# A change to a kernel

A Trainium2 kernel in raw Bass. Each change is traced through the code before it is run; then its result is given, and at the end why.

## The inputs

From the reference program:

~~~python
kernel_name = 'mk_flamingo_gated_d1_seqx_r8_0f966a'
~~~

The reference program's inputs, by name, type and shape:

~~~text
x: float32 [8, 256, 128]
ctx_1024: float32 [8, 64, 128]
g_xattn: float32 [1]
g_ffn: float32 [1]
L0_xattn_Wq: float32 [128, 128]
L0_xattn_Wkv: float32 [128, 256]
L0_xattn_Wout: float32 [128, 128]
L0_xattn_bout: float32 [128]
L0_ffn_Wg: float32 [128, 8]
L0_ffn_bg: float32 [8]
L0_ffn_W1: float32 [8, 128, 512]
L0_ffn_W2: float32 [8, 128, 512]
L0_ffn_W3: float32 [8, 512, 128]
~~~

## The kernel

This version passes the check below. Parts that the changes do not touch are left out, as marked.

~~~python
import concourse.bass as bass
from concourse import mybir
from contextlib import ExitStack
def flamingo_gated_block(nc, x, ctx, g_xattn, g_ffn, wq, wk, wv, wout, bout, wg, bg, w1, w2, w3,
                         slots_dram, answers_dram, out):
    fp32, bf16 = mybir.dt.float32, mybir.dt.bfloat16
    i32, u32 = mybir.dt.int32, mybir.dt.uint32
    ALU = mybir.AluOpType
    ACT = mybir.ActivationFunctionType
    AX = mybir.AxisListType
    B, N, D = x.shape
    M = ctx.shape[1]
    HEADS, HD = 16, 8
    PAIRS = HEADS // 2
    UP = 4
    UNITS = 2 * B
    KEYS = M + N
    T = B * N
    TILES = T // 128
    GROUPS = ((0, 1), (1, 1), (2, 2), (4, 2), (6, 2))
    GROUP_OF = [g for g, (_, n) in enumerate(GROUPS) for _ in range(n)]
    STORES = B // 2
    E, _, H = w1.shape
    HC = H // 128
    TOPK = 2
    CAP = int(T / E * 1.25)
    SLOTS = E * CAP
    ST_TILES = (CAP + 127) // 128
    LAST = CAP - 128 * (ST_TILES - 1)
    SCALE = float(HD) ** -0.5
    QROW = 6 * HD
    KROWS = QROW + 1
    QPART = (0, 0, 0, 1, 1, 2)
    KPART = (0, 1, 2, 0, 1, 0)
    VB = 18
    VBLKS = 3 * PAIRS * 2
    VW = 32
    ROW = D + 2
    NEVER = 1 << 22
    MASKED = -1e30
    CLEAR = 5
    EPS = 1e-5
    es = ExitStack()
    with es:
        def sb(name, shape, dt=fp32):
            return es.enter_context(nc.sbuf_tensor(name, shape, dt))
        def sem(name):
            return es.enter_context(nc.semaphore(name))
        PS = es.enter_context(nc.psum_tensor("PS", [128, 8, 512], fp32))
# ... lines 50 to 93 left out
        idxf = sb("idxf", [128, 4])
        oh = sb("oh", [128, 4, E])
        lab = sb("lab", [128, 2, 2, E], bf16)
        run = sb("run", [128, 2, E], bf16)
        run1 = sb("run1", [128, E], bf16)
        d01 = sb("d01", [128, 2])
        e01 = sb("e01", [128, 2])
        s01 = sb("s01", [128, 2])
        ohp = sb("ohp", [128, 4, E])
        posk = sb("posk", [128, 4])
        over = sb("over", [128, 4])
        slotf = sb("slotf", [128, 4])
        dest = sb("dest", [128, 2, 4], u32)
        pace = sb("pace", [128, 2])
        ptf = pt[:, 1, :, :].rearrange("p b c -> p (b c)")
        hcat = ptf[:, 0:B * KEYS].rearrange("p (b k) -> p b k", k=KEYS)
        o = B * KEYS
        xn = [ptf[:, o + 2 * D * i:o + 2 * D * i + 2 * D].rearrange("p (t d) -> p t d", d=D) for i in range(2)]
        o += 4 * D
        ctxs = ptf[:, o:o + 4 * D].rearrange("p (t d) -> p t d", d=D)
        rq = [work[:, N * i:N * i + N] for i in range(3)]
        rk = [work[:, 3 * N + KEYS * i:3 * N + KEYS * i + KEYS] for i in range(3)]
        att = work[:, 0:4 * D].rearrange("p (a t d) -> p a t d", a=2, t=2)
        ots = work[:, 2 * N:4 * N].rearrange("p (a n) -> p a n", a=2)
        attT = work[:, 4 * N:5 * N]
        h2t = work[:, 5 * N:6 * N]
        def keys_of(r, g):
            b0, n = GROUPS[g]
            return kst[r, b0 * PAIRS * KEYS:(b0 + n) * PAIRS * KEYS].rearrange("p (g b k) -> p g b k", g=PAIRS, b=n)
        def queries_of(r, g):
            b0, n = GROUPS[g]
            return qst[r, b0 * PAIRS * N:(b0 + n) * PAIRS * N].rearrange("p (g b n) -> p g b n", g=PAIRS, b=n)
        kf = kst[:, :].bitcast(fp32)
        o = 0
        def room(n):
            nonlocal o
            o += n
            return kf[:, o - n:o]
        ex = room(E * ST_TILES * ROW).rearrange("p (e s c) -> p e s c", e=E, s=ST_TILES)
        xT = room(2 * CAP).rearrange("p (a c) -> p a c", a=2)
        gate = room(2 * CAP).rearrange("p (a c) -> p a c", a=2)
        hid = room(2 * HC * CAP).rearrange("p (a h c) -> p a h c", a=2, h=HC)
        yr = room(2 * ST_TILES * D).rearrange("p (a s d) -> p a s d", a=2, s=ST_TILES)
        yT = room(CAP)
        kpf = kp[:, :, :, :].rearrange("p a b c -> p (a b c)").bitcast(fp32)
        w1s = kpf[:, 0:2 * H].rearrange("p (a h) -> p a h", a=2)
        w2s = kpf[:, 2 * H:4 * H].rearrange("p (a h) -> p a h", a=2)
        w3s = kpf[:, 4 * H:6 * H].rearrange("p (a c d) -> p a c d", a=2, c=HC)
        def vblock(b, chunk, pair, par):
            v0 = ((b * 3 + chunk) * 2 * PAIRS + 2 * pair + par) * VB
            return vp[:, v0:v0 + VW]
        def vplaces(p0, p1, b, chunk, n):
            v = vp[p0:p1, (b * 3 + chunk) * 2 * PAIRS * VB:(b * 3 + chunk + n) * 2 * PAIRS * VB]
            return bass.AP(tensor=v.tensor, offset=v.offset,
                           ap=[v.ap[0], [2 * VB, n * PAIRS], [VB + HD + 1, 2], [1, HD]])
        def vones(p0, p1, b, chunk, par, n):
            v = vp[p0:p1, (b * 3 + chunk) * 2 * PAIRS * VB + par * VB + 9 * par + HD:
                   (b * 3 + chunk) * 2 * PAIRS * VB + par * VB + 9 * par + HD + 1]
            return bass.AP(tensor=v.tensor, offset=v.offset,
                           ap=[v.ap[0], [3 * 2 * PAIRS * VB, B - b], [2 * VB, n * PAIRS]])
        w_in = sem("w_in")
        x_in = [sem(f"x_in{g}") for g in range(len(GROUPS))]
        ctx_in = sem("ctx_in")
        small_in = sem("small_in")
        zeros_set = sem("zeros_set")
        vp_zeroed = sem("vp_zeroed")
        vp_set = sem("vp_set")
        fixed_in = [sem(f"fixed_in{g}") for g in range(len(GROUPS))]
        consts = sem("consts")
        cast = sem("cast")
        bias_scaled = sem("bias_scaled")
        bias_added = sem("bias_added")
        dram_zero = sem("dram_zero")
        stat = sem("stat")
        eps_added = sem("eps_added")
        rstd_ready = sem("rstd_ready")
        xn_ready = sem("xn_ready")
        ctxT_ready = sem("ctxT_ready")
        ctxT_done = sem("ctxT_done")
        tr_ready = sem("tr_ready")
        hT_ready = sem("hT_ready")
        q_ready = sem("q_ready")
        k_ready = sem("k_ready")
        v_ready = sem("v_ready")
        q1_done = sem("q1_done")
        k1_done = sem("k1_done")
        rq_done = sem("rq_done")
        rk_done = sem("rk_done")
        q2_done = sem("q2_done")
        k2_done = sem("k2_done")
        q3_done = sem("q3_done")
        k3_done = sem("k3_done")
        v_done = sem("v_done")
        stack_in = [sem(f"stack_in{g}") for g in range(len(GROUPS))]
        stack_pool = sem("stack_pool")
        s_ready = sem("s_ready")
        max_done = sem("max_done")
        mT_ready = sem("mT_ready")
        mrow_done = sem("mrow_done")
        m_in = [sem(f"m_in{i}") for i in range(2)]
        st_ready = sem("st_ready")
        exp_done = sem("exp_done")
        sel_done = sem("sel_done")
        pv_done = sem("pv_done")
        ot_done = sem("ot_done")
        oT_ready = sem("oT_ready")
        rec_done = sem("rec_done")
        att_done = sem("att_done")
        attT_ready = sem("attT_ready")
        attT_done = sem("attT_done")
        y_ready = sem("y_ready")
        x1_done = sem("x1_done")
        tanh_done = sem("tanh_done")
        h2_ready = sem("h2_ready")
        h2T_ready = sem("h2T_ready")
        h2T_done = sem("h2T_done")
        row1_done = sem("row1_done")
        lg_ready = sem("lg_ready")
        route = sem("route")
        lab_ready = sem("lab_ready")
        d01_ready = sem("d01_ready")
        e01_done = sem("e01_done")
        pos_ready = sem("pos_ready")
        wts_done = sem("wts_done")
        dest_ready = sem("dest_ready")
        halfway = sem("halfway")
        sent = [sem(f"sent{i}") for i in range(2)]
        wx_in = [sem(f"wx_in{i}") for i in range(2)]
        w3_in = [sem(f"w3_in{i}") for i in range(2)]
        ex_in = [sem(f"ex_in{e}") for e in range(E)]
        xT_ready = sem("xT_ready")
        xT_done = sem("xT_done")
        h_ready = sem("h_ready")
        gate_done = sem("gate_done")
        hid_done = sem("hid_done")
        yT_ready = sem("yT_ready")
        yT_done = sem("yT_done")
        yo_ready = sem("yo_ready")
        last_ready = sem("last_ready")
        yr_done = sem("yr_done")
        added = sem("added")
        stored = sem("stored")
        S_ROUTE = 7
        S_WTS = 5
        S_STAT = 2 * TILES
        N_CONSTS = 16
        EVERY, BATCHES = range(UNITS), range(B)
        SL = 16
        AT_S1 = -2 * SL
        AT_MAX = -2 * SL + 2
        AT_MT = -SL + 2
        AT_MROW = -SL + 3
        AT_S2 = 0
        AT_EXP = 1
        AT_SEL = (9, 17)
        AT_PV = tuple(SL + 5 + 2 * i for i in range(5))
        AT_OTS = SL + 15
        AT_OT = 2 * SL + 1
        AT_INV = 2 * SL + 3
        AT_NORM = 2 * SL + 4
        AT_ATTT = 2 * SL + 6
        AT_ATTC = 2 * SL + 8
        AT_PROJ = 2 * SL + 10
        AT_X1 = 2 * SL + 12
        AT_STAT = (2 * SL + 13, 2 * SL + 15)
        AT_RSTD = 2 * SL + 15
        AT_TOK = 3 * SL + 2
        AT_H2T = 3 * SL + 6
        AT_H2C = 3 * SL + 8
        AT_LG = 3 * SL + 10
        AT_TOP = (3 * SL + 12, 3 * SL + 13, 3 * SL + 15, 4 * SL, 4 * SL + 1, 4 * SL + 3, 4 * SL + 5, 4 * SL + 6)
        AT_E01 = 4 * SL + 4
        AT_POS = 4 * SL + 13
        AT_DEST = (4 * SL + 8, 4 * SL + 15, 5 * SL, 5 * SL + 1, 5 * SL + 2)
        AT_SENT = (5 * SL + 4, 5 * SL + 6, 5 * SL + 12, 5 * SL + 20)
        LATE = B - 2
        LATE_TOP = tuple(3 * SL + 12 + i // 2 for i in range(8))
        LATE_E01 = 3 * SL + 14
        LATE_POS = 3 * SL + 15
        LATE_DEST = (3 * SL + 15, 4 * SL, 4 * SL + 1, 4 * SL + 1, 4 * SL + 2)
        LATE_SENT = ((4 * SL + 3, 4 * SL + 4, 4 * SL + 20, 4 * SL + 21), (4 * SL + 3, 4 * SL + 4, 4 * SL + 5, 4 * SL + 6))
        def due(tick, slot, at):
            n = SL * tick + slot - at
            return n // SL if n % SL == 0 else None
        def batch_due(tick, slot, at, late_at=None):
            U = due(tick, slot, at)
            if U in EVERY and U % 2 and (late_at is None or U // 2 < LATE):
                return U // 2
            if late_at is not None:
                U = due(tick, slot, late_at)
                if U in EVERY and U % 2 and U // 2 >= LATE:
                    return U // 2
            return None
        O = PS[:, 6, 0:N]
        MT = PS[0:2 * UP, 6, N:2 * N]
        OT = PS[:, 7, 0:N].rearrange("p (t j c) -> p t j c", t=2, j=UP)
        MISC = PS[:, 7, N:2 * N]
        LOGITS = PS[:, 7, 0:2 * E].rearrange("p (t e) -> p t e", e=E)
        POS = PS[:, 7, 2 * E:4 * E].rearrange("p (t e) -> p t e", e=E)
        POS_LATE = PS[:, 0, 0:2 * E].rearrange("p (t e) -> p t e", e=E)
        PT_COLS = ((64, 320, 0), (320, 512, 64), (0, 64, 192))
        def positions_at(b):
            return POS_LATE if b >= LATE else POS
        def place(U):
            b = U // 2
            return GROUP_OF[b], b - GROUPS[GROUP_OF[b]][0], UP * (U % 2)
        block = es.enter_context(nc.Block())
        def load_q(eng, g, par, r, landed):
            row = 64 * par + HD * r
            b0, n = GROUPS[g]
            eng.wait_ge((q1_done, q2_done, q3_done)[QPART[r]], b0 + n)
            eng.dma_start(queries_of(slice(row, row + HD), g).rearrange("p g b n -> p g (b n)"),
                          qp[64 * par:64 * par + 64, QPART[r], b0:b0 + n, :].rearrange("p b n -> p (b n)")
                          ).then_inc(landed, 16)
        def load_k(eng, g, par, r, landed):
            row = 64 * par + HD * r
            b0, n = GROUPS[g]
            eng.wait_ge((k1_done, k2_done, k3_done)[KPART[r]], b0 + n)
            eng.dma_start(keys_of(slice(row, row + HD), g).rearrange("p g b k -> p g (b k)"),
                          kp[64 * par:64 * par + 64, KPART[r], b0:b0 + n, :].rearrange("p b k -> p (b k)")
                          ).then_inc(landed, 16)
        def load_part(eng, load, parts_, g, part, landed):
            for r in range(6):
                if parts_[r] == part:
                    load(eng, g, 0, r, landed)
                    load(eng, g, 1, r, landed)
        def load_quarter(eng, g, quarter):
            load, parts_ = ((load_q, QPART), (load_k, KPART))[quarter // 2]
            for part in ((0,), (1, 2))[quarter % 2]:
                load_part(eng, load, parts_, g, part, stack_in[g])
        def stacked(eng, g):
            eng.wait_ge(stack_in[g], 16 * (24 if g else 16))
            if g == 0:
                eng.wait_ge(stack_pool, 16 * 8)
        @block.sync
        def _(sp):
            def load_tokens(g):
                b0, n = GROUPS[g]
                sp.dma_start(xs[:, 2 * b0:2 * (b0 + n), :], x_tiles(x)[:, 2 * b0:2 * (b0 + n), :]).then_inc(x_in[g], 16)
            load_tokens(0)
            for w, s in ((wq, wqs), (wk, wks)):
                sp.dma_start(s[:, :], w).then_inc(w_in, 16)
            load_tokens(1)
            load_tokens(3)
            load_tokens(4)
            for s, w in ((gx, g_xattn.partition_broadcast(128)), (gf, g_ffn.partition_broadcast(128)), (wgs, wg),
                         (bg2[:, 0, :], bg.partition_broadcast(128)), (bg2[:, 1, :], bg.partition_broadcast(128)),
                         (wos, wout), (bb, bout.partition_broadcast(128))):
                sp.dma_start(s[:, :], w).then_inc(small_in, 16)
            def load_minus(g):
                b0, n = GROUPS[g]
                for par in range(2):
                    mn = minus[:, :]
                    sp.dma_start(kst[64 * par + QROW:64 * par + KROWS, b0 * PAIRS * KEYS:(b0 + n) * PAIRS * KEYS]
                                 .rearrange("p (a k) -> p a k", a=n),
                                 bass.AP(tensor=mn.tensor, offset=mn.offset,
                                         ap=[mn.ap[0], [0, n], [1, PAIRS * KEYS]])).then_inc(fixed_in[g], 16)
            sp.wait_ge(consts, 4)
            load_minus(0)
            load_part(sp, load_q, QPART, 0, 0, stack_in[0])
            load_part(sp, load_k, KPART, 0, 0, stack_in[0])
            load_minus(1)
            load_part(sp, load_q, QPART, 0, 2, stack_in[0])
            load_part(sp, load_k, KPART, 0, 2, stack_in[0])
            load_quarter(sp, 1, 0)
            load_quarter(sp, 1, 2)
            load_minus(2)
            def load_maxima(U):
                gp, i, g0 = place(U)
                sp.wait_ge(mrow_done, U + 1)
                for par in range(2):
                    row = 64 * par + QROW
                    sp.dma_start(queries_of(slice(row, row + 1), gp)[:, g0:g0 + UP, i, :],
                                 mrow[UP * par:UP * par + UP, U % 2, :]).then_inc(m_in[U % 2], 16)
            def load_expert(e):
                if e >= 2:
                    sp.wait_ge(h_ready, HC * (e - 1))
                sp.dma_start(w1s[:, e % 2, :], w1[e]).then_inc(wx_in[e % 2], 16)
                sp.dma_start(w2s[:, e % 2, :], w2[e]).then_inc(wx_in[e % 2], 16)
                if e >= 2:
                    sp.wait_ge(yT_ready, e - 1)
                sp.dma_start(w3s[:, e % 2, :, :], w3[e].rearrange("(c p) d -> p c d", p=128)
                             ).then_inc(w3_in[e % 2], 16)
            def store_tokens(g):
                sp.wait_ge(x1_done, 2 * g + 2)
                sp.dma_start(x_tiles(out)[:, 4 * g:4 * g + 4, :], xs[:, 4 * g:4 * g + 4, :]).then_inc(stored, 16)
            load_quarter(sp, 2, 0)
            for tick in range(-1, UNITS):
                if tick + 1 < UNITS:
                    load_maxima(tick + 1)
                if tick < 1:
                    load_quarter(sp, 2, tick + 2)
                elif tick < 9:
                    load_quarter(sp, 3 + (tick - 1) // 4, (tick - 1) % 4)
                    if tick % 4 == 1:
                        load_minus(3 + (tick - 1) // 4)
                if tick == 9:
                    for g in range(len(GROUPS)):
                        stacked(sp, g)
                        sp.wait_ge(fixed_in[g], 32)
                    load_expert(0)
                    load_expert(1)
# ... lines 396 to 398 left out
            for i in range(2):
                sp.wait_ge(sent[i], 16 * 4 * B // 2)
            sp.wait_ge(st_ready, 2 * UP * UNITS)
            for e in range(E):
                r0 = e * CAP
# ... lines 404 to 413 left out
        def _(pool):
# ... lines 415 to 420 left out
            def rstd_of(g):
                b0, n = GROUPS[g]
                t0, t1 = 2 * b0, 2 * (b0 + n)
                pool.wait_ge(stat, 2 * t1)
                nc.gpsimd.tensor_scalar(veps[:, t0:t1], mv[:, t0:t1, 1], 1.0, EPS, ALU.mult, ALU.add
                                        ).then_inc(eps_added, 1)
                pool.wait_ge(eps_added, g + 1)
                nc.gpsimd.tensor_tensor(rstd[:, t0:t1], veps[:, t0:t1], half[:, 0:t1 - t0], ALU.pow
                                        ).then_inc(rstd_ready, 1)
            def third_parts(b):
                pool.wait_ge(q2_done, b + 1)
                nc.gpsimd.tensor_tensor(qp[:, 2, b, :], rq[b % 3], qp[:, 1, b, :], ALU.subtract).then_inc(q3_done, 1)
                pool.wait_ge(k2_done, b + 1)
                nc.gpsimd.tensor_tensor(kp[:, 2, b, :], rk[b % 3], kp[:, 1, b, :], ALU.subtract).then_inc(k3_done, 1)
# ... lines 435 to 477 left out
            def add_bias(b):
                if b == 0:
                    pool.wait_ge(bias_scaled, 1)
                    pool.wait_ge(xn_ready, B)
                bv = bb[:, :]
                xv = xs[:, 2 * b:2 * b + 2, :]
                nc.gpsimd.tensor_tensor(xv, xv, bass.AP(tensor=bv.tensor, offset=bv.offset,
                                                        ap=[bv.ap[0], [0, 2], [1, D]]), ALU.add
                                        ).then_inc(bias_added, 1)
            def clear_slots(n):
                if n == 0:
                    pool.wait_ge(consts, N_CONSTS)
                nc.gpsimd.dma_start(slots_dram.rearrange("(p n) c -> p n c", p=128)[:, CLEAR * n:CLEAR * n + CLEAR, :],
                                    blank[:, :, :]).then_inc(dram_zero, 16)
            def select(U, i):
                pool.wait_ge(exp_done, 2 * UP * U + UP * (i + 1))
                v = pt[:, U % 2, UP * i:UP * i + UP, :]
                last = v[:, :, 0:128].rearrange("p h (c q) -> p h c q", c=2)
                nc.gpsimd.affine_select(out=last, in_=last, compare_op=ALU.is_ge, fill=0.0, base=64,
                                        pattern=[[0, UP], [0, 2], [1, 64]], channel_multiplier=-1).then_inc(sel_done, 1)
                mid = v[:, :, 320:448]
                nc.gpsimd.affine_select(out=mid, in_=mid, compare_op=ALU.is_ge, fill=0.0, base=0,
                                        pattern=[[0, UP], [1, 128]], channel_multiplier=-1).then_inc(sel_done, 1)
            def norm_batch(b):
                pool.wait_ge(stat, S_STAT + 4 * (b + 1))
                nc.gpsimd.tensor_scalar(veps2[:, b % 2, :], mv2[:, b % 2, :, 1], 1.0, EPS, ALU.mult, ALU.add
                                        ).then_inc(eps_added, 1)
                pool.wait_ge(eps_added, len(GROUPS) + b + 1)
                nc.gpsimd.tensor_tensor(rstd2[:, b % 2, :], veps2[:, b % 2, :], half[:, 0:2], ALU.pow
                                        ).then_inc(rstd_ready, 1)
            def send_rows(b, n):
                k, t = n // 2, n % 2
                if n == 0:
                    if b == 0:
                        pool.wait_ge(dram_zero, 16 * (SLOTS // 128 // CLEAR))
                    pool.wait_ge(dest_ready, b + 1)
                    pool.wait_ge(row1_done, b + 1)
                nc.gpsimd.indirect_dma_start(
                    out=slots_dram, out_offset=bass.IndirectOffsetOnAxis(
                        ap=dest[:, b % 2, 2 * t + k:2 * t + k + 1], axis=0),
                    in_=rows[:, b, k, t, :], in_offset=None,
                    bounds_check=SLOTS - 1, oob_is_err=False).then_inc(sent[b % 2], 16)
            for tick in range(-1, UNITS + 7):
                for slot in range(SL):
                    if slot == 4 and tick + 1 in BATCHES:
# ... lines 523 to 552 left out
        def _(act):
# ... lines 554 to 566 left out
            def tokens_turned(b):
                act.wait_ge(tr_ready, b + 1)
                nc.scalar.copy(hcat[:, b, M:KEYS], PS[:, b % 2, 0:N]).then_inc(hT_ready, 1)
# ... lines 570 to 593 left out
            def maxima_row(U):
                act.wait_ge(mT_ready, U + 1)
                if U >= 2:
                    act.wait_ge(m_in[U % 2], 32 * (U // 2))
                nc.scalar.copy(mrow[:, U % 2, :], MT).then_inc(mrow_done, 1)
            def exponentials(U, h):
                n = 2 * UP * U + h
                if h == 0 and U >= 2:
                    act.wait_ge(pv_done, U - 1)
                act.wait_ge(st_ready, n + 1)
                nc.scalar.activation(pt[:, U % 2, h, :], PS[:, 4 + h % 2, :], ACT.Exp, scale=SCALE
                                     ).then_inc(exp_done, 1)
            def values_out(V):
                act.wait_ge(pv_done, V + 1)
                if V == 0:
                    act.wait_ge(q3_done, B)
                    act.wait_ge(k3_done, B)
                if V >= 2:
                    act.wait_ge(oT_ready, V - 1)
                nc.scalar.copy(ots[:, V % 2, :], O).then_inc(ot_done, 1)
            def attention_out(b):
                act.wait_ge(attT_ready, b + 1)
                if b >= 1:
                    act.wait_ge(y_ready, b)
                nc.scalar.copy(attT, MISC).then_inc(attT_done, 1)
            def tokens_turned_again(b):
                act.wait_ge(h2T_ready, b + 1)
                nc.scalar.copy(h2t, MISC).then_inc(h2T_done, 1)
                nc.scalar.copy(rows[:, b, 1, :, 0:D], rows[:, b, 0, :, 0:D]).then_inc(row1_done, 1)
            for tick in range(-1, UNITS + 7):
                for slot in range(SL):
                    for h in range(2 * UP):
                        if (U := due(tick, slot, AT_EXP + 4 * (h // 2) + h % 2)) in EVERY:
                            exponentials(U, h)
                    if (U := due(tick, slot, AT_MROW)) in EVERY:
                        maxima_row(U)
                        if U == 0:
# ... lines 631 to 642 left out
            def tokens_in(e):
                act.wait_ge(xT_ready, e + 1)
                if e >= 2:
                    act.wait_ge(h_ready, HC * (e - 1))
                nc.scalar.copy(xT[:, e % 2, :], PS[:, e % 2, 0:CAP]).then_inc(xT_done, 1)
            def answers_copied(e):
                act.wait_ge(yT_ready, e + 1)
                if e >= 1:
                    act.wait_ge(yo_ready, e)
                nc.scalar.copy(yT, PS[:, 6, 0:CAP]).then_inc(yT_done, 1)
# ... lines 653 to 665 left out
        def _(dve):
            nc.vector.memset(zeros[:, :], 0.0).then_inc(zeros_set, 1)
            nc.vector.memset(vp[:, 0:B // 2 * VBLKS * VB], 0.0).then_inc(vp_zeroed, 1)
            def stats_of(g):
                b0, n = GROUPS[g]
                t0, t1 = 2 * b0, 2 * (b0 + n)
                dve.wait_ge(x_in[g], 16)
                if g >= 1:
                    dve.wait_ge(stat, 2 * t0)
                for t in range(t0, t1):
                    nc.vector.bn_stats(stats[:, t - t0, :], xs[:, t, :]).then_inc(stat, 1)
                for t in range(t0, t1):
                    dve.wait_ge(stat, t0 + t + 1)
                    nc.vector.bn_aggr(mv[:, t, :], stats[:, t - t0, :]).then_inc(stat, 1)
            def norm_tokens(b):
                dve.wait_ge(rstd_ready, GROUP_OF[b] + 1)
                if b >= 2:
                    dve.wait_ge(tr_ready, b - 1)
                for i in range(2):
                    t = 2 * b + i
                    c = nc.vector.tensor_scalar(xn[b % 2][:, i, :], xs[:, t, :], mv[:, t, 0:1], rstd[:, t:t + 1],
                                                ALU.subtract, ALU.mult)
                c.then_inc(xn_ready, 1)
            def parts(b):
                dve.wait_ge(q1_done, b + 1)
                if b >= 3:
                    dve.wait_ge(q3_done, b - 2)
                nc.vector.tensor_tensor(rq[b % 3], PS[:, 2 + b % 2, 0:N], qp[:, 0, b, :], ALU.subtract
                                        ).then_inc(rq_done, 1)
                dve.wait_ge(k1_done, b + 1)
                if b >= 3:
                    dve.wait_ge(k3_done, b - 2)
                nc.vector.tensor_tensor(rk[b % 3], PS[:, 4 + b % 2, 0:KEYS], kp[:, 0, b, :], ALU.subtract
                                        ).then_inc(rk_done, 1)
            def second_part(b):
                dve.wait_ge(rk_done, b + 1)
                nc.vector.tensor_copy(kp[:, 1, b, :], rk[b % 3]).then_inc(k2_done, 1)
# ... lines 703 to 717 left out
            def maxima(U, p):
                n = UP * U + p
                dve.wait_ge(s_ready, n + 1)
                if p == 0 and U >= 2:
                    dve.wait_ge(mT_ready, U - 1)
                a = 2 * (n % 2)
                nc.vector.tensor_reduce(mxb[:, U % 2, 0, :, p], PS[:, a:a + 2, 0:192], axis=AX.X, op=ALU.max)
                nc.vector.tensor_reduce(mxb[:, U % 2, 1, :, p], PS[:, a:a + 2, 192:512], axis=AX.X,
                                        op=ALU.max).then_inc(max_done, 1)
            def invert(V):
                dve.wait_ge(oT_ready, V + 1)
                nc.vector.reciprocal(rec[:, :, :, :], OT[:, :, :, HD:2 * HD + 2:HD + 1]).then_inc(rec_done, 1)
            def normalize(V):
# ... lines 731 to 734 left out
                for t in range(2):
                    rv = rec[:, t, :, :]
                    c = nc.vector.tensor_tensor(
# ... lines 738 to 740 left out
                        ALU.mult)
                c.then_inc(att_done, 1)
            def tokens_norm(b, step):
                base = S_STAT + 4 * b
# ... lines 745 to 760 left out
            def tokens_out(b):
                dve.wait_ge(rstd_ready, len(GROUPS) + b + 1)
                for i in range(2):
                    c = nc.vector.tensor_scalar(rows[:, b, 0, i, 0:D], xs[:, 2 * b + i, :], mv2[:, b % 2, i, 0:1],
                                                rstd2[:, b % 2, i:i + 1], ALU.subtract, ALU.mult)
                c.then_inc(h2_ready, 1)
# ... lines 767 to 811 left out
            def destinations(b, step):
# ... lines 813 to 828 left out
                    nc.vector.tensor_tensor(rows[:, b, 1, :, D + 1], rows[:, b, 0, :, D + 1], e01[:, :], ALU.mult)
                    nc.vector.tensor_reduce(posk[:, :], ohp[:, :, :], axis=AX.X, op=ALU.add).then_inc(wts_done, 1)
                if step == 3:
                    dve.wait_ge(wts_done, wr + 4)
                    nc.vector.tensor_scalar(over[:, :], posk[:, :], float(CAP), float(NEVER), ALU.is_gt, ALU.mult)
                    nc.vector.scalar_tensor_tensor(slotf[:, :], idxf[:, :], float(CAP), posk[:, :], ALU.mult, ALU.add
                                                   ).then_inc(wts_done, 1)
                if step == 4:
                    dve.wait_ge(wts_done, wr + 5)
                    if b >= 2:
                        dve.wait_ge(sent[b % 2], 16 * 4 * (b // 2))
                    nc.vector.scalar_tensor_tensor(dest[:, b % 2, :], slotf[:, :], -1.0, over[:, :], ALU.add, ALU.add
                                                   ).then_inc(dest_ready, 1)
            for tick in range(-2, UNITS + 7):
                for slot in range(SL):
                    for p in range(UP):
                        if (U := due(tick, slot, AT_MAX + 4 * p)) in EVERY:
                            maxima(U, p)
                    if (U := due(tick, slot, AT_INV)) in EVERY:
                        invert(U)
                    if (U := due(tick, slot, AT_NORM)) in EVERY:
                        normalize(U)
                    if (b := batch_due(tick, slot, AT_X1)) in BATCHES:
                        tokens_norm(b, 0)
                    for step in range(2):
                        if (b := batch_due(tick, slot, AT_STAT[step])) in BATCHES:
                            tokens_norm(b, step + 1)
                    if (b := batch_due(tick, slot, AT_TOK)) in BATCHES:
                        tokens_out(b)
                    for step in range(8):
                        if (b := batch_due(tick, slot, AT_TOP[step], LATE_TOP[step])) in BATCHES:
                            top_two(b, step)
                    for step in range(5):
                        if (b := batch_due(tick, slot, AT_DEST[step], LATE_DEST[step])) in BATCHES:
                            destinations(b, step)
            def gated(e, c):
                n = HC * e + c
                dve.wait_ge(gate_done, n + 1)
                nc.vector.tensor_tensor(hid[:, e % 2, c, :], PS[:, 4 + n % 2, 0:CAP], gate[:, n % 2, :],
                                        ALU.mult).then_inc(hid_done, 1)
            def weighted(e):
                if e < E - 1:
                    dve.wait_ge(yo_ready, e + 1)
                if e >= 2:
                    dve.wait_ge(added, 16 * ST_TILES * (e - 1))
                for s in range(ST_TILES):
                    n = 128 if s < ST_TILES - 1 else LAST
                    if e == E - 1:
                        dve.wait_ge(last_ready, s + 1)
                    answers = PS[0:n, 7, 128 * s:128 * s + D] if e < E - 1 else PS[0:n, s % 2, 0:D]
                    nc.vector.tensor_scalar(yr[0:n, e % 2, s, :], answers,
                                            ex[0:n, e, s, D + 1:D + 2], tgf[0:n, 0:1], ALU.mult, ALU.mult
                                            ).then_inc(yr_done, 1)
            for e in range(E):
                for c in range(HC):
                    gated(e, c)
                    if c == 1 and e >= 1:
                        weighted(e - 1)
            weighted(E - 1)
        @block.tensor
        def _(pe):
            def transpose(src, n, bank):
                for i in range(n):
                    c = nc.tensor.transpose(PS[:, bank, 128 * i:128 * i + 128], src[:, i, :], ident[:, :])
                return c
            def turn_tokens_in(b):
                pe.wait_ge(xn_ready, b + 1)
                if b >= 2:
                    pe.wait_ge(hT_ready, b - 1)
                transpose(xn[b % 2], 2, b % 2).then_inc(tr_ready, 1)
            pe.wait_ge(consts, 2)
            pe.wait_ge(ctx_in, 16)
            transpose(ctxs, 4, 7).then_inc(ctxT_ready, 1)
            turn_tokens_in(0)
            turn_tokens_in(1)
            pe.wait_ge(w_in, 48)
            pe.wait_ge(ctxT_done, 1)
            for b in range(B):
                pe.wait_ge(hT_ready, b + 1)
                if b >= 2:
                    pe.wait_ge(rq_done, b - 1)
                nc.tensor.matmul(PS[:, 2 + b % 2, 0:N], wqs[:, :], hcat[:, b, M:KEYS], start=True, stop=True
                                 ).then_inc(q_ready, 1)
                if b >= 2:
                    pe.wait_ge(rk_done, b - 1)
                nc.tensor.matmul(PS[:, 4 + b % 2, 0:KEYS], wks[:, :], hcat[:, b, :], start=True, stop=True
                                 ).then_inc(k_ready, 1)
                if b >= 2:
                    pe.wait_ge(v_done, b - 1)
                for i, k0 in enumerate((0, 128, 192)):
                    c = nc.tensor.matmul(PS[:, 6 + b % 2, 128 * i:128 * i + 128], hcat[:, b, k0:k0 + 128], wvs[:, :],
                                         start=True, stop=True)
                c.then_inc(v_ready, 1)
                if b + 2 < B:
                    turn_tokens_in(b + 2)
            def keep_active(bank, n):
                ov = ones[:, :]
                for _ in range(n):
                    nc.tensor.matmul(PS[:, bank, :], ones[:, :],
                                     bass.AP(tensor=ov.tensor, offset=ov.offset, ap=[ov.ap[0], [0, 4], [1, 128]]),
                                     start=True, stop=True)
            def scores(U, p):
                gp, i, g0 = place(U)
                n = UP * U + p
                if p == 0 and U % 2 == 0 and i == 0:
                    stacked(pe, gp)
                if n >= 2:
                    pe.wait_ge(max_done, n - 1)
                a = 2 * (n % 2)
                heads = []
                for par in range(2):
                    heads.append((PS[:, a + par, :], slice(64 * par, 64 * par + QROW), slice(64 * par, 64 * par + 64)))
                for bank, r, _ in heads:
                    nc.tensor.matmul(bank[:, 0:192], queries_of(r, gp)[:, g0 + p, i, 0:128],
                                     keys_of(r, gp)[:, g0 + p, i, 0:192], start=True, stop=False)
                for bank, r, _ in heads:
                    nc.tensor.matmul(bank[:, 192:512], queries_of(r, gp)[:, g0 + p, i, 128:256],
                                     keys_of(r, gp)[:, g0 + p, i, :], start=False, stop=False)
                for bank, _, h in heads:
                    mk = maskb[h, :]
                    dst = bank[:, 64:192]
                    nc.tensor.matmul(bass.AP(tensor=dst.tensor, offset=dst.offset, ap=[dst.ap[0], [320, 2], [1, 128]]),
                                     halves[h, 0, :],
                                     bass.AP(tensor=mk.tensor, offset=mk.offset, ap=[mk.ap[0], [0, 2], [1, 128]]),
                                     start=False, stop=False)
                for bank, _, h in heads:
                    mk = maskb[h, 0:64]
                    dst = bank[:, 128:192]
                    c = nc.tensor.matmul(bass.AP(tensor=dst.tensor, offset=dst.offset,
                                                 ap=[dst.ap[0], [320, 2], [1, 64]]),
                                         halves[h, 1, :],
                                         bass.AP(tensor=mk.tensor, offset=mk.offset, ap=[mk.ap[0], [0, 2], [1, 64]]),
                                         start=False, stop=True)
                c.then_inc(s_ready, 1)
            def scores_t(U, p, par):
                gp, i, g0 = place(U)
                if p == 0 and par == 0:
                    pe.wait_ge(m_in[U % 2], 32 * (U // 2 + 1))
                    pe.wait_ge(fixed_in[gp], 32)
                n = UP * U + p
                if n >= 1:
                    pe.wait_ge(exp_done, 2 * n - 1 + par)
                r = slice(64 * par, 64 * par + KROWS)
                for k0, (c0, c1, q0) in zip((0, 128, 192), PT_COLS):
                    c = nc.tensor.matmul(PS[:, 4 + par, c0:c1], keys_of(r, gp)[:, g0 + p, i, k0:k0 + 128],
                                         queries_of(r, gp)[:, g0 + p, i, q0:N], start=True, stop=True)
                c.then_inc(st_ready, 1)
            def values(V, step):
                b, g0 = V // 2, UP * (V % 2)
                if step == 0:
                    pe.wait_ge(sel_done, 4 * (V + 1))
                    if V >= 1:
                        pe.wait_ge(ot_done, V)
                    pe.wait_ge(mrow_done, min(V + 3, UNITS))
                chunk = step // 2
                c0, c1, q0 = PT_COLS[chunk]
                for par in ((0,), (1,), (0,), (1,), (0, 1))[step]:
                    for j in range(UP):
                        c = nc.tensor.matmul(O[VW * j:VW * j + VW, q0:N], vblock(b, chunk, g0 + j, par),
                                             pt[:, V % 2, 2 * j + par, c0:c1],
                                             start=(chunk == 0 and par == 0), stop=(chunk == 2 and par == 1))
                if step == 4:
                    c.then_inc(pv_done, 1)
            def maxima_t(U):
                pe.wait_ge(max_done, UP * (U + 1))
                if U == 0:
                    pe.wait_ge(v_done, B)
                if U >= 1:
                    pe.wait_ge(mrow_done, U)
                if U >= 3:
                    pe.wait_ge(ot_done, U - 2)
                for t in range(2):
                    c = nc.tensor.matmul(MT[:, 128 * t:128 * t + 128],
                                         mxb[:, U % 2, t, :, :].rearrange("p q g -> p (q g)"), identb[:, :],
                                         start=True, stop=True)
                c.then_inc(mT_ready, 1)
            def turn_values(V):
                pe.wait_ge(ot_done, V + 1)
                if V >= 1:
                    pe.wait_ge(att_done, V)
                if V % 2 == 0 and V >= 2:
                    pe.wait_ge(x1_done, V // 2)
                if V % 2 == 0 and V >= 4:
                    pe.wait_ge(wts_done, S_WTS * (V // 2 - 2) + 3)
                if V % 2 and V >= 3:
                    pe.wait_ge(route, S_ROUTE * ((V - 3) // 2) + 1)
                for t in range(2):
                    c = nc.tensor.transpose(PS[:, 7, 128 * t:128 * t + 128], ots[:, V % 2, 128 * t:128 * t + 128],
                                            ident[:, :])
                c.then_inc(oT_ready, 1)
            def turn_attention(b):
                pe.wait_ge(att_done, 2 * b + 2)
                for t in range(2):
                    c = nc.tensor.transpose(MISC[:, 128 * t:128 * t + 128], att[:, b % 2, t, :], ident[:, :])
                c.then_inc(attT_ready, 1)
            def project(b):
                pe.wait_ge(attT_done, b + 1)
                if b == 0:
                    pe.wait_ge(small_in, 16 * 7)
                for t in range(2):
                    c = nc.tensor.matmul(MISC[:, 128 * t:128 * t + 128], attT[:, 128 * t:128 * t + 128], wos[:, :],
                                         start=True, stop=True)
                c.then_inc(y_ready, 1)
            def turn_tokens(b):
                pe.wait_ge(h2_ready, b + 1)
                pe.wait_ge(att_done, min(2 * b + 3, UNITS))
                for t in range(2):
                    c = nc.tensor.transpose(MISC[:, 128 * t:128 * t + 128], rows[:, b, 0, t, 0:D], ident[:, :])
                c.then_inc(h2T_ready, 1)
            def logits(b):
                pe.wait_ge(h2T_done, b + 1)
                for t in range(2):
                    c = nc.tensor.matmul(LOGITS[:, t, :], h2t[:, 128 * t:128 * t + 128], wgs[:, :],
                                         start=True, stop=True)
                c.then_inc(lg_ready, 1)
            def positions(b):
                if b == 0:
                    pe.wait_ge(consts, N_CONSTS)
                pe.wait_ge(lab_ready, b + 1)
                pe.wait_ge(route, S_ROUTE * b)
                if b < LATE:
                    pe.wait_ge(x1_done, b + 2)
                elif b > LATE:
                    pe.wait_ge(wts_done, S_WTS * (b - 1) + 3)
                else:
                    pe.wait_ge(max_done, UP * UNITS)
                pos = positions_at(b)
                cur, rn = lab[:, b % 2, :, :], run[:, b % 2, :]
                nc.tensor.matmul(pos[:, 0, :], tri[:, :], cur[:, 0, :], start=True, stop=False)
                nc.tensor.matmul(pos[:, 0, :], ones[:, :], rn, start=False, stop=True)
                nc.tensor.matmul(pos[:, 1, :], tri[:, :], cur[:, 1, :], start=True, stop=False)
                nc.tensor.matmul(pos[:, 1, :], ones[:, :], cur[:, 0, :], start=False, stop=False)
                nc.tensor.matmul(pos[:, 1, :], ones[:, :], rn, start=False, stop=True).then_inc(pos_ready, 1)
            pe.wait_ge(consts, 12)
            pe.wait_ge(cast, 1)
            pe.wait_ge(rq_done, B)
            pe.wait_ge(rk_done, B)
            for tick in range(-2, UNITS + 7):
                for slot in range(SL):
                    for p in range(UP):
                        if (U := due(tick, slot, AT_S2 + 4 * p)) in EVERY:
                            scores_t(U, p, 0)
                        if (U := due(tick, slot, AT_S1 + 4 * p)) in EVERY:
                            scores(U, p)
                        if (U := due(tick, slot, AT_S2 + 4 * p)) in EVERY:
                            scores_t(U, p, 1)
                    if tick <= 0 and slot % 4 == 0:
                        if tick == -2 and slot == 0:
                            pe.wait_ge(v_done, B)
                        keep_active(7, 2 if tick == 0 else 1)
                    if UNITS - 2 <= tick < UNITS + 3 and slot % 4 == 0:
                        if tick == UNITS - 2 and slot == 0:
                            pe.wait_ge(max_done, UP * UNITS)
                        keep_active(1, 2)
                    if (U := due(tick, slot, AT_MT)) in EVERY:
                        maxima_t(U)
                    for step in range(5):
                        if (V := due(tick, slot, AT_PV[step])) in EVERY:
                            values(V, step)
                    if (V := due(tick, slot, AT_OT)) in EVERY:
                        turn_values(V)
                    if (b := batch_due(tick, slot, AT_ATTT)) in BATCHES:
                        turn_attention(b)
                    if (b := batch_due(tick, slot, AT_PROJ)) in BATCHES:
                        project(b)
                    if (b := batch_due(tick, slot, AT_H2T)) in BATCHES:
                        turn_tokens(b)
                    if (b := batch_due(tick, slot, AT_LG)) in BATCHES:
                        logits(b)
                    if (b := batch_due(tick, slot, AT_POS, LATE_POS)) in BATCHES:
                        positions(b)
            keep_active(1, 12)
            pe.wait_ge(halfway, 1)
            keep_active(1, 10)
            pe.wait_ge(halfway, 2)
            keep_active(1, 12)
            def turn(e):
                pe.wait_ge(ex_in[e], 32)
                if e >= 2:
                    pe.wait_ge(xT_done, e - 1)
                for s in range(ST_TILES):
                    n = 128 if s < ST_TILES - 1 else LAST
                    c = nc.tensor.transpose(PS[:, e % 2, 128 * s:128 * s + n], ex[0:n, e, s, 0:D], ident[0:n, 0:n])
                c.then_inc(xT_ready, 1)
            def up(e, c):
                if c == 0:
                    pe.wait_ge(wx_in[e % 2], 32 * (e // 2 + 1))
                    pe.wait_ge(xT_done, e + 1)
                n = HC * e + c
                if n >= 2:
                    pe.wait_ge(hid_done, n - 1)
                nc.tensor.matmul(PS[:, 2 + n % 2, 0:CAP], w1s[:, e % 2, 128 * c:128 * c + 128], xT[:, e % 2, :],
                                 start=True, stop=True)
                nc.tensor.matmul(PS[:, 4 + n % 2, 0:CAP], w2s[:, e % 2, 128 * c:128 * c + 128], xT[:, e % 2, :],
                                 start=True, stop=True).then_inc(h_ready, 1)
            def down(e):
                pe.wait_ge(w3_in[e % 2], 16 * (e // 2 + 1))
                pe.wait_ge(hid_done, HC * (e + 1))
                if e >= 1:
                    pe.wait_ge(yT_done, e)
                for c in range(HC):
                    m = nc.tensor.matmul(PS[:, 6, 0:CAP], w3s[:, e % 2, c, :], hid[:, e % 2, c, :],
                                         start=(c == 0), stop=(c == HC - 1))
                m.then_inc(yT_ready, 1)
            def turn_back(e):
                pe.wait_ge(yT_done, e + 1)
                if e >= 1:
                    pe.wait_ge(yr_done, ST_TILES * e)
                for s in range(ST_TILES):
                    n = 128 if s < ST_TILES - 1 else LAST
                    m = nc.tensor.transpose(PS[0:n, 7, 128 * s:128 * s + D], yT[:, 128 * s:128 * s + n], ident[:, :])
                m.then_inc(yo_ready, 1)
            def down_last():
                e = E - 1
                pe.wait_ge(w3_in[e % 2], 16 * (e // 2 + 1))
                pe.wait_ge(hid_done, HC * (e + 1))
                for s in range(ST_TILES):
                    n = 128 if s < ST_TILES - 1 else LAST
                    if s >= 2:
                        pe.wait_ge(yr_done, ST_TILES * e + s - 1)
                    for c in range(HC):
                        m = nc.tensor.matmul(PS[0:n, s % 2, 0:D], hid[:, e % 2, c, 128 * s:128 * s + n],
                                             w3s[:, e % 2, c, :], start=(c == 0), stop=(c == HC - 1))
                    m.then_inc(last_ready, 1)
            turn(0)
            up(0, 0)
            for e in range(E):
                for c in range(1, HC):
                    if c == HC - 1 and e + 1 < E:
                        turn(e + 1)
                    up(e, c)
                    if c == 1 and e >= 1:
                        turn_back(e - 1)
                if e + 1 < E:
                    up(e + 1, 0)
                    down(e)
            down_last()
    return nc
def x_tiles(ap):
    return ap.rearrange("b (t p) d -> p (b t) d", p=128)
def kernel(x, ctx_1024, g_xattn, g_ffn, L0_xattn_Wq, L0_xattn_Wkv, L0_xattn_Wout, L0_xattn_bout,
           L0_ffn_Wg, L0_ffn_bg, L0_ffn_W1, L0_ffn_W2, L0_ffn_W3):
    import numpy as _np
    import concourse.bacc as _bacc
    from concourse import mybir as _mybir
    from concourse.bass_utils import run_bass_kernel_spmd as _run
    def by_parity(w):
        return _np.asarray(w).reshape(128, 8, 2, 8).transpose(0, 2, 3, 1).reshape(128, 128)
    wkv = _np.asarray(L0_xattn_Wkv)
    ins = {"x": x, "ctx": ctx_1024, "g_xattn": g_xattn, "g_ffn": g_ffn, "wq": by_parity(L0_xattn_Wq),
           "wk": by_parity(wkv[:, :128]), "wv": wkv[:, 128:], "wout": L0_xattn_Wout, "bout": L0_xattn_bout,
           "wg": L0_ffn_Wg, "bg": L0_ffn_bg, "w1": L0_ffn_W1, "w2": L0_ffn_W2, "w3": L0_ffn_W3}
    nc = _bacc.Bacc("TRN2", target_bir_lowering=False, num_devices=1)
    arrays, args = {}, {}
    for name, a in ins.items():
        a = _np.ascontiguousarray(a)
        arrays[f"in_{name}"] = a
        args[name] = nc.dram_tensor(f"in_{name}", a.shape, _mybir.dt.from_np(a.dtype), kind="ExternalInput").ap()
    fp32 = _mybir.dt.float32
    args["slots_dram"] = nc.dram_tensor("slots", (8 * 320, 130), fp32, kind="Internal").ap()
    args["answers_dram"] = nc.dram_tensor("answers", (2 * 2048, 128), fp32, kind="Internal").ap()
    args["out"] = nc.dram_tensor("out_0", (8, 256, 128), fp32, kind="ExternalOutput").ap()
# ... lines 1191 to 1194 left out
~~~

## The check

Each version is built for the chip and then run in the instruction-level simulator with its race detector on. The run must end, and the outputs must be finite and agree with the reference within bounds. A version can fail by a data race, a semaphore race, a deadlock, NaN or inf, wrong values, a read of memory that it has not written, or a refusal by the build. The simulator fills memory that was never written with NaN and refuses most reads of bytes that still belong to an earlier tile.

## Change 1, to the kernel above

~~~diff
--- before.py
+++ after.py
@@ -241,8 +241,8 @@
         SL = 16
         AT_S1 = -2 * SL
         AT_MAX = -2 * SL + 2
-        AT_MT = -SL + 2
-        AT_MROW = -SL + 3
+        AT_MT = -SL + 4
+        AT_MROW = -SL + 5
         AT_S2 = 0
         AT_EXP = 1
         AT_SEL = (9, 17)
@@ -976,7 +976,10 @@
             def values(V, step):
                 b, g0 = V // 2, UP * (V % 2)
                 if step == 0:
-                    pe.wait_ge(sel_done, 4 * (V + 1))
+                    pe.wait_ge(sel_done, 4 * V + 3)
+                if step == 2:
+                    pe.wait_ge(sel_done, 4 * V + 4)
+                if step == 0:
                     if V >= 1:
                         pe.wait_ge(ot_done, V)
                     pe.wait_ge(mrow_done, min(V + 3, UNITS))
@@ -1031,12 +1034,12 @@
                 c.then_inc(y_ready, 1)
             def turn_tokens(b):
                 pe.wait_ge(h2_ready, b + 1)
-                pe.wait_ge(att_done, min(2 * b + 3, UNITS))
                 for t in range(2):
                     c = nc.tensor.transpose(MISC[:, 128 * t:128 * t + 128], rows[:, b, 0, t, 0:D], ident[:, :])
                 c.then_inc(h2T_ready, 1)
             def logits(b):
                 pe.wait_ge(h2T_done, b + 1)
+                pe.wait_ge(att_done, min(2 * b + 3, UNITS))
                 for t in range(2):
                     c = nc.tensor.matmul(LOGITS[:, t, :], h2t[:, 128 * t:128 * t + 128], wgs[:, :],
                                          start=True, stop=True)
~~~

### Trace

1. The diff, hunk by hunk.
 - `AT_MT` goes from -14 to -12 and `AT_MROW` from -13 to -11. This touches `maxima_t` (MT, bank 6, columns 256:512, partitions 0:8), `maxima_row`, `mxb`, `mrow`, `mT_ready` and `mrow_done`.
 - `values` step 0 waits for `sel_done` 4V+3 and step 2 for 4V+4. This touches `pt` and O (bank 6, columns 0:256).
 - `turn_tokens` loses the wait on `att_done` min(2b+3, 16), and `logits` gains it. This touches bank 7: MISC (256:512), OT (0:256) and LOGITS (0:2E).

2. Can the later `maxima_t` land inside an accumulation group of bank 6? `maxima_t(U)` now runs at tick U-1, slot 4. `values(V)` has offsets 21, 23, 25, 27, 29, so it runs at tick V+1, slots 5 to 13. At tick 1, `maxima_t(2)` is issued at slot 4 and `values(0,0)` at slot 5. Its `start=True` therefore clears bits before the group opens. Matmuls run in program order, so no partial sum is lost.

3. Can PE write O while ACT reads MT? `values(0,0)` waits for `mrow_done` 3, which `maxima_row(2)` gives at ACT tick 1, slot 5. In the other direction, `maxima_t(U)` waits for `ot_done` U-2 and `mrow_done` U. Middle trip: `maxima_t(8)` at tick 7 waits for `ot_done` 6 and `mrow_done` 8. Last: `values(15)` waits for min(18,16)=16. Those lines cover both directions.

4. Does the move create a cycle? In ACT slot 5, `exponentials(U,2)` now precedes `maxima_row`. It needs `st_ready` 8U+3, given by `scores_t(U,1,0)` at PE slot 4, before `values`. `scores(t+2,1)` at slot 4 waits for `max_done` 4t+8, which is the same count `maxima_t(t+1)` needs. DVE `maxima(t+2,0)` needs `mT_ready` t+1, from tick t-1. SP only needs `mrow_done`, and `scores_t(t+1)` comes a tick later. The printed waits form no cycle. ACT lines 631-642 are left out.

5. Is `sel_done` 4V+3 enough for steps 0 and 1? Pool increments in the order last(i=0), mid(i=0), last(i=1), mid(i=1). Chunk 0 reads columns 64:320, while "last" writes 0:128 and "mid" writes 320:448. Count 4V+3 means both "last" selects are done, and `select(V,1)` had itself waited for all eight exponentials. For V=0 the counts are 3 then 4; for V=7, 31 then 32; for V=15, 63 then 64. Chunk 1 (320:512) starts at step 2, behind 4V+4, and chunk 2 (0:64) follows.

6. Can those increments arrive out of order? All come from Pool. Each core takes its instructions in order and an instruction completes when all eight cores are done, so "mid" cannot complete before the preceding "last". The threshold has one meaning.

7. What did the wait in `turn_tokens` protect? `turn_tokens(b)` is due at tick 2b+4, slot 6, and writes bank 7, columns 256:512, on all partitions. In the same tick PE runs `turn_values(2b+2)` at slot 1 into bank 7, columns 0:256. DVE then reads OT in `invert` at slot 3, and `normalize` follows at slot 4, ending with `att_done` 2b+3. `normalize`'s operand lines are partly left out, but `invert` prints its read of `OT[..., HD:2*HD+2:HD+1]`.

8. Does the remaining wait cover this? `h2_ready` b+1 comes from `tokens_out(b)` at DVE slot 2, before `invert` in DVE program order. For b=0, at tick 4, `h2_ready` 1 can be reached while `invert(2)` has not started.

9. Does another PE wait between slots 1 and 6 of tick 4 cover it? `scores(6,1)` needs `max_done` 24, from tick 3. `scores_t(4,1,*)` needs `exp_done`. `maxima_t(5)` needs `max_done` 24, `mrow_done` 5 and `ot_done` 3. `values(3,0)` needs `sel_done` 15, `ot_done` 3 and `mrow_done` 6. Neither Pool `select` nor the ACT functions involved wait on `rec_done` or `att_done` in printed lines. Nothing orders DVE's `invert(2)` before PE's transposes.

10. Do disjoint columns excuse it? The Trainium skill's PSUM page says two engines in one bank and quadrant collide even at different columns, reads included. The kernel guards this elsewhere: `positions` waits for `x1_done` b+2 though its columns differ. ACT's `copy(h2t, MISC)` may likewise overlap the DVE reads.

11. Does `logits` stay correct? It writes over OT's columns after `att_done` 2b+3, so the bytes are protected. For b=7 the old wait was 16, and `normalize(15)` lies ticks earlier; the exposure is b=0 to 6.

12. The first two hunks close. The third leaves PE writes and DVE reads of bank 7 unordered, first at b=0. A detector keyed on order should report it; one needing actual overlap might not, since slots 4 and 5 delay PE. The forecast is a bank conflict.

Verdict before the run: it fails with a data race (chance of passing: 22 in 100).

### Result

The version failed with a data race.

~~~text
PsumBankConflict: PSUM bank conflict (core 0): PE WRITE(PS) and the earlier DVE READ(PS) both use PSUM bank 7, partitions 0-31, and nothing orders them: the earlier instruction is DVE instruction #140 and engine PE is only synchronized with DVE instructions through #139.
Prior Instruction I-1817 : DVE Reciprocal wait:S[oT_ready]>=3 out=[dt.float32@rec_set:[[16, 128], [1, 16]]] in=[dt.float32@PS_set+3592:[[4096, 128], [32, 8], [9, 2]]]  update:S[rec_done]++1
Current Instruction I-3149 :  PE Matmult wait:S[h2_ready]>=1 out=[dt.float32@PS_set+3840:[[4096, 128], [1, 128]]] in=[dt.float32@ident_set:[[128, 128], [1, 128]], dt.float32@rows_set:[[4160, 128], [1, 128]]] start_tensor_calc=True stop_tensor_calc=True is_transpose=True tile_size=(128, 128) tile_position=(0, 0) 
  F
~~~

## Trying a fix

Step 8 found it: I-1817, waiting for `oT_ready` 3, is `invert(2)`; I-3149, behind `h2_ready` 1, is `turn_tokens(0)`. Both use bank 7, at columns 8 and 256. `normalize(2)` likely reads OT too, so the transposes need `att_done`, not `rec_done`.

~~~diff
--- before.py
+++ after.py
@@ -1035,4 +1035,5 @@
             def turn_tokens(b):
                 pe.wait_ge(h2_ready, b + 1)
+                pe.wait_ge(att_done, min(2 * b + 3, UNITS))
                 for t in range(2):
                     c = nc.tensor.transpose(MISC[:, 128 * t:128 * t + 128], rows[:, b, 0, t, 0:D], ident[:, :])
~~~

For b=0 the transposes now wait for `att_done` 3, after `invert(2)` and `normalize(2)`; ACT's copy of MISC follows through `h2T_ready`. The same holds up to b=6, and b=7 waits for 16. `normalize` comes two slots before `turn_tokens`, so no cycle appears. The wait in `logits` becomes redundant but harmless. The later `maxima_t` and split `sel_done` waits stay; a fault of theirs after tick 4, or in left-out lines, is the small remaining risk. Chance of passing: 94 in 100.

The patched version passed the check.

The run confirms that the restored wait removes the conflict; the patched version was not run on a chip. The patch cures the fault by putting back the wait that the third hunk took out of `turn_tokens`; the wait left in `logits` adds nothing. That `normalize` reads OT was a guess at left-out lines, marked as likely. The first two hunks passed together, so neither is proven alone.

## Why change 1 failed

The Trainium skill's PSUM page makes bank and quadrant the unit of conflict, so reads and writes at disjoint columns need an order too. Before the change, `pe.wait_ge(att_done, min(2 * b + 3, UNITS))` in `turn_tokens` supplied it: `normalize` gives that count after `invert` in DVE's order.

On a chip, an actual overlap raises `PSUM_COLLISION` and spoils reads. Whether the timing makes them overlap is not run; the missing order itself is a real hazard.

The trace in hindsight. The forecast of a bank conflict was right. Steps 7 to 10 decided it. Step 12 doubted whether a detector might need actual overlap; the message says "nothing orders them", which settles that. The patched version keeps the first two hunks and passes, which supports steps 2 to 6 in the simulator, for both hunks together. Step 7 rested partly on left-out `normalize` lines, and step 4 left ACT lines open; the finding needs only the printed `invert` read. Step 11 is loose on b=7: `normalize(15)`, at tick 17, slot 4, lies one tick and two slots before `turn_tokens(7)`, at tick 18, slot 6, and distance alone is no order. There `h2_ready` 8 gives the order, since `tokens_out(7)` follows `normalize(15)` in DVE's order.

To carry over. When a semaphore wait moves past a PSUM write, list every other engine's access to that bank and quadrant, at any columns, and, for each access that must come first, check that a wait still ahead of the write counts, directly or through other engines' waits, an increment made by that access or by work ordered after it.
